# A change to a kernel

A Trainium2 kernel in raw Bass. Each change is traced through the code before it is run; then its result is given, and at the end why.

## The inputs

From the reference program:

~~~python
kernel_name = 'mk_gnn_resnorm_d2_gnn_r8_2baa54'
~~~

The reference program's inputs, by name, type and shape:

~~~text
x: float32 [12500, 128]
src: int32 [412500]
dst: int32 [412500]
edge_attr_4: float32 [412500, 4]
edge_attr_64: float32 [412500, 64]
node_vec1: float32 [12500, 1]
L0_gnn_W1: float32 [128, 128]
L0_gnn_b1: float32 [128]
L0_gnn_W2: float32 [128, 128]
L0_gnn_b2: float32 [128]
L1_gnn_W_sc0: float32 [32, 32]
L1_gnn_W_sc1: float32 [32, 32]
L1_gnn_W_l1_0: float32 [32, 32]
L1_gnn_W_l1_1: float32 [32, 32]
L1_gnn_W_fc1: float32 [64, 64]
L1_gnn_W_fc2: float32 [64, 128]
L1_gnn_W_l2_A0: float32 [32, 32]
L1_gnn_W_l2_B0: float32 [32, 32]
L1_gnn_W_l2_C1: float32 [32, 32]
L1_gnn_W_l2_D1: float32 [32, 32]
L1_gnn_W_l3_A: float32 [32, 1]
L1_gnn_W_l3_B: float32 [32, 1]
~~~

## The kernel

This version passes the check below. Parts that the changes do not touch are left out, as marked.

~~~python
from contextlib import ExitStack
import numpy as np
import concourse.bass as bass
from concourse import mybir
from concourse.alu_op_type import AluOpType as ALU
ACT = mybir.ActivationFunctionType
AX = mybir.AxisListType
F32 = mybir.dt.float32
BF16 = mybir.dt.bfloat16
I32 = mybir.dt.int32
P = 128
N = 12500
E = 412500
D = 128
MUL = 32
ES = 64
NB = -(-N // P)
TAIL = N - (NB - 1) * P
T = 8
GE = P * T
NG = -(-E // GE)
SLOTS = 8
# ... lines 23 to 27 left out
TC = -(-NG // P)
QB = 4
NQ = (NB - 1) // QB
PEELED = 8
AHEAD = 4
assert PEELED % AHEAD == 0 and NQ % AHEAD == 0
EPS = 1e-5
K_MSG = 1.679 / 8.0 / 4.0 / 8.0
K_DOT = K_MSG / 3.0 ** 0.5
K_F = 1.0 / 32.0 ** 0.5
# ... lines 38 to 60 left out
def staged_steps(engine, stages, slots=2):
    def round_of(i, slot):
        for k, stage in enumerate(stages):
            if stage is not None and (not isinstance(i, int) or 0 <= i - k <= NQ):
                last = isinstance(i, int) and i - k == NQ
# ... lines 66 to 82 left out
def later(g, n):
    return not isinstance(g, int) or g >= n
# ... lines 85 to 89 left out
class Bounds:
    def __init__(self, engine, name, c):
        self.engine, self.c = engine, c
        self.pairs = [[engine.alloc_register(f"{name}_{p}{i}") for i in range(4)] for p in "ab"]
    def load(self, g, pair):
        self.engine.load(self.pairs[pair], self.c.bounds[0:1, bass.ds(g * 2, 4)])
    def load_next(self, g, slot):
        if slot % 2 == 1 and (not isinstance(g, int) or g + 1 < NG):
            self.load(g + 1, (slot // 2 + 1) % 2)
# ... lines 99 to 255 stand in the diff
            return ctx.enter_context(nc.semaphore(name))
        xk = sb("h_x", [P, NB, D])
        src_i = sb("h_src", [HP, HC], I32)
        part_i = sb("h_part", [HP, HC], I32)
# ... lines 260 to 266 left out
        degree = sb("h_degree", [P, NB])
        root = sb("h_root", [P, NB])
        counts = ctx.enter_context(nc.psum_tensor("h_counts", [NB, 512], F32))
        turned = ctx.enter_context(nc.psum_tensor("h_turned", [P, 512], F32))
# ... lines 271 to 286 stand in the diff
                sp.dma_start(vec_rows[NB - 1:NB, 0:TAIL],
                             node_vec[(NB - 1) * P:N, :].rearrange("(b p) e -> b (p e)", b=1)).then_inc(landed, 16)
                for b0, k in pieces:
# ... lines 290 to 306 stand in the diff
                dve.wait_ge(split, 1)
                dve.tensor_copy(hi[:], part_i[:]).then_inc(split, 1)
                dve.wait_ge(split, 2)
                dve.tensor_scalar(part_i[:], src_i[:], P - 1, None, ALU.bitwise_and).then_inc(split, 1)
# ... lines 311 to 313 left out
                def chunk(i, b):
                    dve.tensor_tensor(one_hi[:, b], hi[:, None, bass.ds(i * HT, HT)].to_broadcast([HP, NB, HT]),
                                      iota_t[0:HP, 0:NB, :], ALU.is_equal)
                    dve.tensor_tensor(one_lo[:, b], lo[:, None, bass.ds(i * HT, HT)].to_broadcast([HP, P, HT]),
                                      iota_t[0:HP, :, :], ALU.is_equal).then_inc(hot, 1)
# ... lines 319 to 325 left out
                dve.tensor_copy(count_rows[:], counts[:, 0:P]).then_inc(rows_ready, 1)
                dve.wait_ge(turned_ready, 1)
                dve.tensor_scalar(degree[:], turned[:, 0:NB], 1.0, None, ALU.max).then_inc(degree_ready, 1)
                dve.tensor_copy(c.node_vec[:], turned[:, P:P + NB])
                dve.wait_ge(root_ready, 1)
# ... lines 331 to 345 stand in the diff
                    pe.wait_ge(hot, i + 1)
                    for t in range(HT):
                        mm = pe.matmul(counts[:, 0:P], one_hi[:, b, :, t], one_lo[:, b, :, t],
                                       start=first and t == 0, stop=last and t == HT - 1)
# ... lines 350 to 358 left out
                pe.wait_ge(landed, 32)
                pe.transpose(turned[:, 0:NB], count_rows[:], c.ident[0:NB, 0:NB])
                pe.transpose(turned[:, P:P + NB], vec_rows[:], c.ident[0:NB, 0:NB]).then_inc(turned_ready, 1)
def convolve_edges(nc, c, name, table, edges, acc, degree_row):
    ctx = ExitStack()
    with ctx:
        def sb(n, shape, dt=F32):
            return ctx.enter_context(nc.sbuf_tensor(f"{name}_{n}", shape, dt))
        def ps(n, sides=1):
            return ctx.enter_context(nc.psum_tensor(f"{name}_{n}", [P, sides, 512], F32))
        def sem(n):
            return ctx.enter_context(nc.semaphore(f"{name}_{n}"))
        ends = sb("ends", [P, SLOTS, 2 * T], I32)
        rows = sb("rows", [P, SLOTS, T, D])
        rel = sb("rel", [P, T])
        hot = sb("hot", [P, 2, T, P])
        iota = ps("iota")
        sums = ps("sums", 2)
        counts = ps("counts", 2)
# ... lines 378 to 380 left out
        cleared = sem("cleared")
# ... lines 382 to 385 left out
        with nc.Block() as block:
            @block.sync
            def _(sp):
                past_reg, landed_reg = sp.alloc_register(f"{name}_sp_past"), sp.alloc_register(f"{name}_sp_landed")
                def body(g, slot, r):
                    if later(g, SLOTS):
                        past = worked_out(sp, past_reg, g - (SLOTS - 1))
                        landed = worked_out(sp, landed_reg, r * (16 * T))
                        sp.wait_ge(groups_past, past)
                        sp.wait_ge(rows_landed[slot], landed)
# ... lines 396 to 399 left out
            def _(pool):
                landed_reg, past_reg = pool.alloc_register(f"{name}_pool_landed"), pool.alloc_register(f"{name}_pool_past")
                def body(g, slot, r):
                    landed = worked_out(pool, landed_reg, r * 16 + 16)
                    past = worked_out(pool, past_reg, g - (SLOTS - 2))
                    pool.wait_ge(ends_landed[0], 16)
                    pool.wait_ge(ends_landed[slot], landed)
# ... lines 407 to 415 left out
            def _(dve):
# ... lines 417 to 421 left out
                dve.tensor_copy(iota[:, 0, 0:P], c.iota[:]).then_inc(cleared, 1)
# ... lines 423 to 428 left out
                bounds = Bounds(dve, name + "_dve_bound", c)
# ... lines 430 to 435 left out
                def add_sums():
                    at = dve.snap(before, min_val=0, max_val=NB)
# ... lines 438 to 495 left out
def inward_degrees(nc, c, degree_row, degree_dram):
    ctx = ExitStack()
    with ctx:
        rows = ctx.enter_context(nc.sbuf_tensor("i_rows", [NB, P], F32))
# ... lines 500 to 502 left out
        stored, landed, turned_ready, degree_ready, root_ready, din_ready = [
            ctx.enter_context(nc.semaphore("i_" + n))
# ... lines 505 to 507 left out
            def _(sp):
                sp.dma_start(degree_dram.rearrange("(a b) p -> a (b p)", a=1),
                             degree_row[0:1, 0:NB, :].rearrange("a b p -> a (b p)")).then_inc(stored, 16)
                sp.wait_ge(stored, 16)
                sp.dma_start(rows[:], degree_dram).then_inc(landed, 16)
            @block.tensor
            def _(pe):
                pe.wait_ge(landed, 16)
                pe.transpose(turned[:, 0:NB], rows[:], c.ident[0:NB, 0:NB]).then_inc(turned_ready, 1)
            @block.scalar
            def _(act):
                act.wait_ge(degree_ready, 1)
                act.activation(root[:], degree[:], ACT.Sqrt).then_inc(root_ready, 1)
            @block.vector
            def _(dve):
                dve.wait_ge(turned_ready, 1)
                dve.tensor_scalar(degree[:], turned[:, 0:NB], 1.0, None, ALU.max).then_inc(degree_ready, 1)
                dve.wait_ge(root_ready, 1)
                dve.reciprocal(c.din[:], root[:]).then_inc(din_ready, 1)
                dve.wait_ge(din_ready, 1)
                dve.tensor_tensor(c.dinout[:], c.din[:], c.dout[:], ALU.mult)
def first_nodes(nc, c, acc, table):
    ctx = ExitStack()
# ... lines 531 to 535 left out
        agg_ready, prod_ready, bias_ready, made = [
            ctx.enter_context(nc.semaphore("n1_" + n)) for n in ("agg_ready", "prod_ready", "bias_ready", "made")]
        stored = [ctx.enter_context(nc.semaphore(f"n1_stored{i}")) for i in range(2)]
        with nc.Block() as block:
            @block.gpsimd
            def _(pool):
                def body(i, b, blocks):
                    if later(i, 2):
                        pool.wait_ge(made, i - 1)
                    k = len(blocks)
                    pool.tensor_tensor(bias[:, b, 0:k], c.b1[:, None, :].to_broadcast([P, k, D]),
                                       c.dout[:, bass.ds(i * QB, k), None].to_broadcast([P, k, D]),
                                       ALU.mult).then_inc(bias_ready, 1)
                node_steps(pool, body)
            @block.scalar
            def _(act):
                def body(i, b, blocks):
                    if later(i, 2):
                        act.wait_ge(prod_ready, i - 1)
                    act.activation(agg[:, b, 0:len(blocks)], acc[:, bass.ds(i * QB, len(blocks)), :],
                                   ACT.Copy).then_inc(agg_ready, 1)
                node_steps(act, body)
            @block.tensor
            def _(pe):
                def body(i, b, blocks):
                    pe.wait_ge(agg_ready, i + 1)
                    if later(i, 2):
                        pe.wait_ge(made, i - 1)
                    for j, n in enumerate(blocks):
                        mm = pe.matmul(prod[b][0:n, j, :], agg[:, b, j, 0:n], c.w1[:], start=True, stop=True)
                    mm.then_inc(prod_ready, 1)
                node_steps(pe, body)
# ... lines 568 to 581 left out
            def _(sp):
                def body(i, b, blocks):
                    sp.wait_ge(made, i + 1)
                    for p, s, rows in rows_of(table, i, blocks):
                        sp.dma_start(rows, out[p, b, s]).then_inc(stored[b], 16)
                node_steps(sp, body)
                for b in range(2):
                    sp.wait_ge(stored[b], 16 * stores_of(b))
# ... lines 590 to 593 left out
    def __init__(self, nc, ctx, name):
        sb = lambda n, shape: ctx.enter_context(nc.sbuf_tensor(name + n, shape, F32))
        self.stats = sb("stats", [P, QB, 6])
        self.mean_var = sb("mean_var", [P, 2, QB, 2])
        self.root = sb("root", [P, 2, QB])
        self.rstd = sb("rstd", [P, 2, QB])
        self.shift = sb("shift", [P, 2, QB])
        self.eps = sb("eps", [P, 1])
        self.reg = nc.vector.alloc_register(name + "stats_due")
    def semaphores(self, sem):
        self.set_up, self.stats_ready, self.var_ready, self.root_ready, self.rstd_ready, self.shift_ready = [
            sem(n) for n in ("norm_set_up", "stats_ready", "var_ready", "root_ready", "rstd_ready", "shift_ready")]
# ... lines 606 to 609 left out
    def statistics(self, dve, y, i, b, blocks):
        for j, n in enumerate(blocks):
            last = dve.bn_stats(self.stats[0:n, j, :], y[0:n, j])
        last.then_inc(self.stats_ready, 1)
        due = worked_out(dve, self.reg, i + 1)
        dve.wait_ge(self.set_up, 1)
        dve.wait_ge(self.stats_ready, due)
        for j, n in enumerate(blocks):
            last = dve.bn_aggr(self.mean_var[0:n, b, j, :], self.stats[0:n, j, :])
        last.then_inc(self.var_ready, 1)
    def take_root(self, act, i, b, blocks):
        act.wait_ge(self.var_ready, i + 1)
        if later(i, 2):
            act.wait_ge(self.rstd_ready, i - 1)
        act.activation(self.root[:, b, 0:len(blocks)], self.mean_var[:, b, 0:len(blocks), 1], ACT.Sqrt,
                       bias=self.eps[:, 0:1]).then_inc(self.root_ready, 1)
# ... lines 626 to 628 left out
    def invert_and_shift(self, dve, i, b, blocks):
        self.invert_root(dve, i, b, blocks)
        dve.wait_ge(self.rstd_ready, i + 1)
        k = len(blocks)
        dve.scalar_tensor_tensor(self.shift[:, b, 0:k], self.mean_var[:, b, 0:k, 0], -1.0, self.rstd[:, b, 0:k],
                                 ALU.mult, ALU.mult).then_inc(self.shift_ready, 1)
    def apply_scaled(self, act, y, out, i, b, blocks):
        act.wait_ge(self.shift_ready, i + 1)
        for j, n in enumerate(blocks):
            last = act.activation(out[0:n, j], y[0:n, j], ACT.Identity, bias=self.shift[0:n, b, j:j + 1],
                                  scale=self.rstd[0:n, b, j:j + 1])
        return last
# ... lines 641 to 647 left out
    ctx = ExitStack()
    with ctx:
        def sb(n, shape):
            return ctx.enter_context(nc.sbuf_tensor("n2_" + n, shape, F32))
        def sem(n):
            return ctx.enter_context(nc.semaphore("n2_" + n))
# ... lines 654 to 663 left out
        both = [ctx.enter_context(nc.psum_tensor(f"n2_both{b}", [P, QB, 2 * D], F32)) for b in range(2)]
# ... lines 665 to 668 left out
        landed = [sem(f"landed{i}") for i in range(AHEAD)]
# ... lines 670 to 674 left out
                def load(i, slot, blocks):
                    if later(i, AHEAD):
                        sp.wait_ge(xb_ready, i - (AHEAD - 1))
                    for p, sl, rows in rows_of(x, i, blocks):
                        sp.dma_start(xin[p, slot, sl], rows).then_inc(tail if blocks[-1] < P else landed[slot], 16)
# ... lines 680 to 778 left out
                def normalise(i, b, blocks):
                    s.invert_root(dve, i, b, blocks)
                    if later(i, 2):
                        dve.wait_ge(turned_ready, i - 1)
                        dve.wait_ge(x1_stored[b], (i - b) * 8)
                    s.apply(dve, y[:, b], x1[:, b], i, b, blocks).then_inc(x1_ready, 1)
                staged_steps(dve, [residual, normalise])
def product_edges(nc, c, table, edges, attr, scalars, acc_ad, acc_bc):
    ctx = ExitStack()
    with ctx:
        def sb(n, shape, dt=F32):
            return ctx.enter_context(nc.sbuf_tensor("t_" + n, shape, dt))
        def ps(n, shape=(P, 512)):
            return ctx.enter_context(nc.psum_tensor("t_" + n, list(shape), F32))
        def sem(n):
            return ctx.enter_context(nc.semaphore("t_" + n))
# ... lines 795 to 797 left out
        rows = sb("rows", [P, SLOTS, T, D])
# ... lines 799 to 813 left out
        loaded = [sem(f"loaded{i}") for i in range(SLOTS)]
        rows_landed = [sem(f"rows_landed{i}") for i in range(SLOTS)]
        groups_past, cleared, rel_ready, hot_ready, sums_ready, sums_added = [
            sem(n) for n in ("groups_past", "cleared", "rel_ready", "hot_ready", "sums_ready", "sums_added")]
# ... lines 818 to 821 left out
        with nc.Block() as block:
# ... lines 823 to 953 left out
            def _(dve):
# ... lines 955 to 963 left out
                bounds = Bounds(dve, "t_dve_bound", c)
# ... lines 965 to 970 left out
                LINKS = 5
                def add_sums():
                    at = dve.snap(before, min_val=0, max_val=NB)
                    of = dve.snap(side_before, min_val=0, max_val=1)
# ... lines 975 to 979 left out
                def messages(g, slot, r):
# ... lines 981 to 986 left out
                    base = g * LINKS
                    wide = [P, T, 3, MUL]
                    dve.wait_ge(loaded[slot], r * 48 + 48)
# ... lines 990 to 995 left out
                    dve.tensor_tensor(cg[:], w[:, :, 2 * MUL:3 * MUL], g0, ALU.mult).then_inc(chain_sem, 1)
# ... lines 997 to 1001 left out
                    dve.wait_ge(chain_sem, base + 3)
                    dve.tensor_tensor(dot[:], ge[:, :, 0], ge[:, :, 1], ALU.add).then_inc(chain_sem, 1)
# ... lines 1004 to 1006 left out
                    dve.wait_ge(chain_sem, base + 4)
                    dve.tensor_tensor(dot3[:], dot[:], ge[:, :, 2], ALU.add).then_inc(chain_sem, 1)
                    dve.wait_ge(chain_sem, base + 5)
                    dve.tensor_tensor(msg_bc[:, b, :, 0:MUL], w[:, :, 3 * MUL:4 * MUL], dot3[:], ALU.mult
                                      ).then_inc(msg_ready, 1)
                def body(g, slot, r):
                    first, past = bounds.of(slot)
                    messages(g, slot, r)
                    dve.wait_ge(loaded[slot], r * 48 + 48)
# ... lines 1016 to 1019 left out
                    with dve.Fori(first, past) as blk:
                        to = dve.snap(side, min_val=0, max_val=1)
# ... lines 1022 to 1032 left out
                        dve.tensor_scalar(rel[:], rel[:], float(-P), None, ALU.add).then_inc(rel_ready, 1)
# ... lines 1034 to 1036 left out
def last_nodes(nc, c, acc_ad, acc_bc, x1_dram, skip_dram, out_dram):
    ctx = ExitStack()
    with ctx:
        def sb(n, shape):
            return ctx.enter_context(nc.sbuf_tensor("n3_" + n, shape, F32))
        def sem(n):
            return ctx.enter_context(nc.semaphore("n3_" + n))
        W = D + 1
        agg = sb("agg", [P, 2, 2, QB, P])
        x1 = sb("x1", [P, AHEAD, QB, D])
# ... lines 1047 to 1053 stand in the diff
                                     "sin_arg", "cos", "sin", "sin_vec")]
        s = Norm(nc, ctx, "n3_")
        conv = [ctx.enter_context(nc.psum_tensor(f"n3_conv{b}", [P, 2, 512], F32)) for b in range(2)]
        agg_ready, conv_ready, conv_kept, angles, trig_ready, mix_ready, y_ready, out_ready, tail = [
            sem(n) for n in ("agg_ready", "conv_ready", "conv_kept", "angles", "trig_ready", "mix_ready",
                             "y_ready", "out_ready", "tail")]
        skip_turned = sem("skip_turned")
        s.semaphores(sem)
        landed = [sem(f"landed{i}") for i in range(AHEAD)]
        stored = [sem(f"stored{i}") for i in range(2)]
        with nc.Block() as block:
            @block.sync
            def _(sp):
                def load(i, slot, blocks):
                    if later(i, AHEAD):
                        sp.wait_ge(mix_ready, i - (AHEAD - 1))
                    for dst, src in ((x1, x1_dram), (skip, skip_dram)):
                        for p, sl, rows in rows_of(src, i, blocks):
                            sp.dma_start(dst[p, slot, sl], rows).then_inc(tail if blocks[-1] < P else landed[slot], 16)
                def store(i, slot, blocks):
                    b = slot % 2
                    sp.wait_ge(out_ready, i + 1)
                    for p, sl, rows in rows_of(out_dram, i, blocks):
                        sp.dma_start(rows, out[p, b, sl]).then_inc(stored[b], 16)
                staged_steps(sp, [load, None, None, None, None, store], AHEAD)
                for b in range(2):
                    sp.wait_ge(stored[b], 16 * stores_of(b))
            @block.scalar
            def _(act):
                def stage_sums(i, b, blocks):
# ... lines 1084 to 1086 left out
                    act.activation(agg[:, b, 0, 0:k], acc_ad[:, bass.ds(i * QB, k), :], ACT.Copy)
                    act.activation(agg[:, b, 1, 0:k], acc_bc[:, bass.ds(i * QB, k), :], ACT.Copy
                                   ).then_inc(agg_ready, 1)
                node_steps(act, stage_sums)
                act.wait_ge(angles, 9)
# ... lines 1092 to 1102 stand in the diff
                def mixed(i, slot, blocks):
                    b = slot % 2
                    if blocks[-1] < P:
                        pool.wait_ge(tail, 32 * len(blocks))
                        parts = [(slice(0, n), slice(j, j + 1)) for j, n in enumerate(blocks)]
                    else:
                        pool.wait_ge(landed[slot], (i - slot) * (32 // AHEAD) + 32)
# ... lines 1110 to 1112 left out
                    for p, sl in parts:
                        rows, k = p.stop, sl.stop - sl.start
                        last = pool.tensor_tensor(
                            turned_skip[p, sl], skip[p, slot, sl],
                            cos[p, bass.ds(i * QB + sl.start, k), None].to_broadcast([rows, k, D]), ALU.mult)
                    last.then_inc(skip_turned, 1)
# ... lines 1119 to 1121 left out
                    for p, sl in parts:
                        last = pool.tensor_tensor(mix[p, b, sl], turned_skip[p, sl], x1[p, slot, sl], ALU.add)
                    last.then_inc(mix_ready, 1)
                staged_steps(pool, [mixed], AHEAD)
            @block.tensor
            def _(pe):
                def body(i, b, blocks):
# ... lines 1129 to 1131 left out
                    for j, n in enumerate(blocks):
                        to = conv[b][0:n, j // 2, (j % 2) * W:(j % 2 + 1) * W]
# ... lines 1134 to 1138 left out
            def _(dve):
                dve.memset(raw[:], 0.0)
                s.clear(dve)
                def keep(i, b, blocks):
# ... lines 1143 to 1145 left out
                    for j, k, n in pairs:
                        both = conv[b][0:n, j // 2, (j % 2) * W:(j % 2 + k) * W].rearrange("p (k w) -> p k w", k=k)
                        dve.tensor_copy(acc_ad[0:n, bass.ds(i * QB + j, k), :], both[:, :, 0:D])
                        last = dve.tensor_copy(raw[0:n, bass.ds(i * QB + j, k)], both[:, :, D])
                    last.then_inc(conv_kept, 1)
# ... lines 1151 to 1158 left out
                link(4, dve.scalar_tensor_tensor(r1[:], whole[:], -TAU_A, angle[:], ALU.mult, ALU.add))
                link(5, dve.scalar_tensor_tensor(r2[:], whole[:], -TAU_B, r1[:], ALU.mult, ALU.add))
                link(6, dve.scalar_tensor_tensor(r3[:], whole[:], -TAU_C, r2[:], ALU.mult, ALU.add))
                link(7, dve.scalar_tensor_tensor(fold[:], r3[:], -1.0, r3[:], ALU.mult, ALU.max))
                link(8, dve.tensor_scalar(cos_arg[:], fold[:], -1.0, PI / 2, ALU.mult, ALU.add))
# ... lines 1164 to 1184 stand in the diff
    bounds_dram = dram("bounds_dram", [TC * P, 2], I32)
    base_dram = dram("base_dram", [TC * P])
    degree_dram = dram("degree_dram", [NB, P])
    table_0, table_1, table_2 = (dram(f"table_{i}", [N, D]) for i in range(3))
# ... lines 1189 to 1192 left out
    ctx = ExitStack()
    with ctx:
        def sb(name, shape, dt=F32):
            return ctx.enter_context(nc.sbuf_tensor(name, shape, dt))
        c = Kept()
        c.iota = sb("c_iota", [P, P])
        c.ident = sb("c_ident", [P, P])
        c.one_row = sb("c_one_row", [P, 1])
        c.w1, c.w2 = sb("c_w1", [D, D]), sb("c_w2", [D, D])
        c.b1, c.b2 = sb("c_b1", [P, D]), sb("c_b2", [P, D])
        c.w_node = sb("c_w_node", [D, 2 * D])
        c.w_ad, c.w_bc = sb("c_w_ad", [P, D + 1]), sb("c_w_bc", [P, D + 1])
        c.w_fc1 = sb("c_w_fc1", [2 * ES, 2 * ES])
        c.w_fc2 = sb("c_w_fc2", [2 * ES, 2 * P])
        c.bounds = sb("c_bounds", [1, TC * P * 2], I32)
# ... lines 1208 to 1216 stand in the diff
                inward_degrees(nc, c, degree_row, degree_dram)
            first_nodes(nc, c, acc, table_1)
            convolve_edges(nc, c, "c2", table_1, edges, acc, None)
            second_nodes(nc, c, x, acc, x1_dram, table_2, skip_dram)
        with nc.sbuf_tensor("acc_ad", [D, NB + 1, P], F32) as acc_ad, \
                nc.sbuf_tensor("acc_bc", [D, NB + 1, P], F32) as acc_bc:
# ... lines 1223 to 1227 left out
def kernel(**inputs):
    import concourse.bacc as bacc
    from concourse.bass_utils import run_bass_kernel_spmd
    src, dst = np.asarray(inputs["src"]), np.asarray(inputs["dst"])
# ... lines 1232 to 1235 left out
    dst_groups = np.concatenate([dst[:full], far, dst[full:]]).reshape(NG, GE)
# ... lines 1237 to 1249 left out
    node_vec = given("node_vec1", inputs["node_vec1"])
# ... lines 1251 to 1255 left out
~~~

## The check

Each version is built for the chip and then run in the instruction-level simulator with its race detector on. The run must end, and the outputs must be finite and agree with the reference within bounds. A version can fail by a data race, a semaphore race, a deadlock, NaN or inf, wrong values, a read of memory that it has not written, or a refusal by the build. The simulator fills memory that was never written with NaN and refuses most reads of bytes that still belong to an earlier tile.

## Change 1, to the kernel above

~~~diff
--- before.py
+++ after.py
@@ -99,157 +99,158 @@
     def of(self, slot):
         pair = self.pairs[slot // 2 % 2]
         return pair[slot % 2 * 2], pair[slot % 2 * 2 + 1]
-def constants(nc, c, w):
-    ctx = ExitStack()
-    with ctx:
+class Constants:
+    def __init__(self, nc, ctx, c, w):
+        self.c, self.w, self.n_loads = c, w, 0
         def sb(name, shape, dt=F32):
             return ctx.enter_context(nc.sbuf_tensor(name, shape, dt))
         def sem(name):
             return ctx.enter_context(nc.semaphore(name))
-        iota_i = sb("iota_i", [P, P], I32)
-        col_i = sb("col_i", [P, 1], I32)
-        col = sb("col", [P, 1])
-        vec_i = sb("vec_i", [P, 3, MUL], I32)
-        vec_hit = sb("vec_hit", [P, 3, MUL])
-        vec_mask = sb("vec_mask", [P, 3])
-        quad_i = sb("quad_i", [P, 4], I32)
-        quad_ge = sb("quad_ge", [P, 4])
-        quad_mask = sb("quad_mask", [P, 4])
-        w_f = sb("w_f", [P, MUL])
-        w_sc = sb("w_sc", [P, MUL])
-        w_ad = sb("w_ad", [P, MUL])
-        w_bc = sb("w_bc", [P, MUL])
-        l3 = sb("l3", [P, 2])
-        loaded = sem("weights_loaded")
-        iotas = sem("iotas_made")
-        cleared = sem("weights_cleared")
-        made = sem("masks_made")
-        n_loads = [0]
-        with nc.Block() as block:
-            @block.gpsimd
-            def _(pool):
-                pool.iota(iota_i[:], [[1, P]], base=0, channel_multiplier=0).then_inc(iotas, 1)
-                pool.iota(col_i[:], [[1, 1]], base=0, channel_multiplier=1).then_inc(iotas, 1)
-                pool.iota(vec_i[:], [[1, 3], [3, MUL]], base=MUL, channel_multiplier=-1).then_inc(iotas, 1)
-                pool.iota(quad_i[:], [[-MUL, 4]], base=0, channel_multiplier=1).then_inc(iotas, 1)
-            @block.sync
-            def _(sp):
-                def load(dst, src):
-                    n_loads[0] += 1
-                    sp.dma_start(dst, src).then_inc(loaded, 16)
-                load(c.w1[:], w["L0_gnn_W1"])
-                load(c.w2[:], w["L0_gnn_W2"])
-                load(c.b1[:], w["L0_gnn_b1"].partition_broadcast(P))
-                load(c.b2[:], w["L0_gnn_b2"].partition_broadcast(P))
-                load(w_f[0:MUL, :], w["L1_gnn_W_l1_0"])
-                load(w_sc[0:MUL, :], w["L1_gnn_W_sc0"])
-                for dst, name in ((w_f, "L1_gnn_W_l1_1"), (w_sc, "L1_gnn_W_sc1")):
-                    src = w[name]
-                    load(dst[MUL:P, :], bass.AP(tensor=src.tensor, offset=src.offset,
-                                                ap=[[MUL, MUL], [0, 3], [1, MUL]]))
-                load(w_ad[0:MUL, :], w["L1_gnn_W_l2_A0"])
-                load(w_bc[0:MUL, :], w["L1_gnn_W_l2_B0"])
-                for k in range(3):
-                    rows = slice(MUL * (k + 1), MUL * (k + 2))
-                    load(w_ad[rows, :], w["L1_gnn_W_l2_D1"])
-                    load(w_bc[rows, :], w["L1_gnn_W_l2_C1"])
-                sp.wait_ge(cleared, 1)
-                load(l3[0:MUL, 0:1], w["L1_gnn_W_l3_A"])
-                load(l3[0:MUL, 1:2], w["L1_gnn_W_l3_B"])
-                for i in range(2):
-                    half = slice(ES * i, ES * (i + 1))
-                    load(c.w_fc1[half, half], w["L1_gnn_W_fc1"])
-                    for to, at in enumerate((0, 2, 1, 3)):
-                        load(c.w_fc2[half, P * i + MUL * to:P * i + MUL * (to + 1)],
-                             w["L1_gnn_W_fc2"][:, MUL * at:MUL * (at + 1)])
-            @block.vector
-            def _(dve):
-                dve.memset(l3[:], 0.0)
-                dve.memset(c.w_fc1[:], 0.0)
-                dve.memset(c.w_fc2[:], 0.0).then_inc(cleared, 1)
-                dve.memset(c.one_row[:], 1.0)
-                dve.wait_ge(iotas, 4)
-                dve.tensor_copy(c.iota[:], iota_i[:]).then_inc(made, 1)
-                dve.tensor_copy(col[:], col_i[:]).then_inc(made, 1)
-                dve.tensor_scalar(vec_hit[:], vec_i[:], 0.0, None, ALU.is_equal).then_inc(made, 1)
-                dve.tensor_scalar(quad_ge[:], quad_i[:], 0.0, None, ALU.is_ge).then_inc(made, 1)
-                dve.wait_ge(made, 4)
-                dve.tensor_scalar(c.ident[:], c.iota[:], col[:, 0:1], None, ALU.is_equal)
-                dve.tensor_reduce(vec_mask[:], vec_hit[:], AX.X, ALU.add).then_inc(made, 1)
-                dve.scalar_tensor_tensor(quad_mask[:], quad_i[:], float(MUL), quad_ge[:],
-                                         ALU.is_lt, ALU.mult).then_inc(made, 1)
-                dve.wait_ge(made, 6)
-                dve.wait_ge(loaded, 16 * n_loads[0])
-                dve.tensor_scalar(c.w_node[:, 0:MUL], w_f[:], quad_mask[:, 0:1], K_F, ALU.mult, ALU.mult)
-                dve.tensor_scalar(c.w_node[:, D:D + MUL], w_sc[:], quad_mask[:, 0:1], K_F, ALU.mult, ALU.mult)
-                for k in range(3):
-                    at = MUL * (k + 1)
-                    out = slice(MUL + k, D, 3)
-                    dve.tensor_scalar(c.w_node[:, at:at + MUL], w_f[:], vec_mask[:, k:k + 1], K_F,
-                                      ALU.mult, ALU.mult)
-                    dve.tensor_scalar(c.w_node[:, D + MUL + k:2 * D:3], w_sc[:], vec_mask[:, k:k + 1], K_F,
-                                      ALU.mult, ALU.mult)
-                    dve.tensor_scalar(c.w_ad[:, out], w_ad[:], quad_mask[:, k + 1:k + 2], K_MSG,
-                                      ALU.mult, ALU.mult)
-                    dve.tensor_scalar(c.w_bc[:, out], w_bc[:], quad_mask[:, k + 1:k + 2], K_MSG,
-                                      ALU.mult, ALU.mult)
-                dve.tensor_scalar(c.w_ad[:, 0:MUL], w_ad[:], quad_mask[:, 0:1], K_MSG, ALU.mult, ALU.mult)
-                dve.tensor_scalar(c.w_bc[:, 0:MUL], w_bc[:], quad_mask[:, 0:1], K_DOT, ALU.mult, ALU.mult)
-                dve.tensor_scalar(c.w_ad[:, D:D + 1], l3[:, 0:1], 0.1 * K_MSG, None, ALU.mult)
-                dve.tensor_scalar(c.w_bc[:, D:D + 1], l3[:, 1:2], 0.1 * K_DOT, None, ALU.mult)
-def bounds_table(nc, c, dst_groups, bounds_dram, base_dram):
-    ctx = ExitStack()
-    with ctx:
+        self.iota_i = sb("iota_i", [P, P], I32)
+        self.col_i = sb("col_i", [P, 1], I32)
+        self.col = sb("col", [P, 1])
+        self.vec_i = sb("vec_i", [P, 3, MUL], I32)
+        self.vec_hit = sb("vec_hit", [P, 3, MUL])
+        self.vec_mask = sb("vec_mask", [P, 3])
+        self.quad_i = sb("quad_i", [P, 4], I32)
+        self.quad_ge = sb("quad_ge", [P, 4])
+        self.quad_mask = sb("quad_mask", [P, 4])
+        self.w_f = sb("w_f", [P, MUL])
+        self.w_sc = sb("w_sc", [P, MUL])
+        self.w_ad = sb("w_ad", [P, MUL])
+        self.w_bc = sb("w_bc", [P, MUL])
+        self.l3 = sb("l3", [P, 2])
+        self.loaded = sem("weights_loaded")
+        self.iotas = sem("iotas_made")
+        self.cleared = sem("weights_cleared")
+        self.made = sem("masks_made")
+    def make_iotas(self, pool):
+        pool.iota(self.iota_i[:], [[1, P]], base=0, channel_multiplier=0).then_inc(self.iotas, 1)
+        pool.iota(self.col_i[:], [[1, 1]], base=0, channel_multiplier=1).then_inc(self.iotas, 1)
+        pool.iota(self.vec_i[:], [[1, 3], [3, MUL]], base=MUL, channel_multiplier=-1).then_inc(self.iotas, 1)
+        pool.iota(self.quad_i[:], [[-MUL, 4]], base=0, channel_multiplier=1).then_inc(self.iotas, 1)
+    def load(self, sp):
+        c, w = self.c, self.w
+        def load(dst, src):
+            self.n_loads += 1
+            sp.dma_start(dst, src).then_inc(self.loaded, 16)
+        load(c.w1[:], w["L0_gnn_W1"])
+        load(c.w2[:], w["L0_gnn_W2"])
+        load(c.b1[:], w["L0_gnn_b1"].partition_broadcast(P))
+        load(c.b2[:], w["L0_gnn_b2"].partition_broadcast(P))
+        load(self.w_f[0:MUL, :], w["L1_gnn_W_l1_0"])
+        load(self.w_sc[0:MUL, :], w["L1_gnn_W_sc0"])
+        for dst, name in ((self.w_f, "L1_gnn_W_l1_1"), (self.w_sc, "L1_gnn_W_sc1")):
+            src = w[name]
+            load(dst[MUL:P, :], bass.AP(tensor=src.tensor, offset=src.offset,
+                                        ap=[[MUL, MUL], [0, 3], [1, MUL]]))
+        load(self.w_ad[0:MUL, :], w["L1_gnn_W_l2_A0"])
+        load(self.w_bc[0:MUL, :], w["L1_gnn_W_l2_B0"])
+        for k in range(3):
+            rows = slice(MUL * (k + 1), MUL * (k + 2))
+            load(self.w_ad[rows, :], w["L1_gnn_W_l2_D1"])
+            load(self.w_bc[rows, :], w["L1_gnn_W_l2_C1"])
+        sp.wait_ge(self.cleared, 1)
+        load(self.l3[0:MUL, 0:1], w["L1_gnn_W_l3_A"])
+        load(self.l3[0:MUL, 1:2], w["L1_gnn_W_l3_B"])
+        for i in range(2):
+            half = slice(ES * i, ES * (i + 1))
+            load(c.w_fc1[half, half], w["L1_gnn_W_fc1"])
+            for to, at in enumerate((0, 2, 1, 3)):
+                load(c.w_fc2[half, P * i + MUL * to:P * i + MUL * (to + 1)],
+                     w["L1_gnn_W_fc2"][:, MUL * at:MUL * (at + 1)])
+    def make_masks(self, dve):
+        c = self.c
+        dve.memset(self.l3[:], 0.0)
+        dve.memset(c.w_fc1[:], 0.0)
+        dve.memset(c.w_fc2[:], 0.0).then_inc(self.cleared, 1)
+        dve.memset(c.one_row[:], 1.0)
+        dve.wait_ge(self.iotas, 4)
+        dve.tensor_copy(c.iota[:], self.iota_i[:]).then_inc(self.made, 1)
+        dve.tensor_copy(self.col[:], self.col_i[:]).then_inc(self.made, 1)
+        dve.tensor_scalar(self.vec_hit[:], self.vec_i[:], 0.0, None, ALU.is_equal).then_inc(self.made, 1)
+        dve.tensor_scalar(self.quad_ge[:], self.quad_i[:], 0.0, None, ALU.is_ge).then_inc(self.made, 1)
+        dve.wait_ge(self.made, 4)
+        dve.tensor_scalar(c.ident[:], c.iota[:], self.col[:, 0:1], None, ALU.is_equal)
+        dve.tensor_reduce(self.vec_mask[:], self.vec_hit[:], AX.X, ALU.add).then_inc(self.made, 1)
+        dve.scalar_tensor_tensor(self.quad_mask[:], self.quad_i[:], float(MUL), self.quad_ge[:],
+                                 ALU.is_lt, ALU.mult).then_inc(self.made, 1)
+    def scale_weights(self, dve):
+        c = self.c
+        dve.wait_ge(self.made, 6)
+        dve.wait_ge(self.loaded, 16 * self.n_loads)
+        dve.tensor_scalar(c.w_node[:, 0:MUL], self.w_f[:], self.quad_mask[:, 0:1], K_F, ALU.mult, ALU.mult)
+        dve.tensor_scalar(c.w_node[:, D:D + MUL], self.w_sc[:], self.quad_mask[:, 0:1], K_F, ALU.mult, ALU.mult)
+        for k in range(3):
+            at = MUL * (k + 1)
+            out = slice(MUL + k, D, 3)
+            dve.tensor_scalar(c.w_node[:, at:at + MUL], self.w_f[:], self.vec_mask[:, k:k + 1], K_F,
+                              ALU.mult, ALU.mult)
+            dve.tensor_scalar(c.w_node[:, D + MUL + k:2 * D:3], self.w_sc[:], self.vec_mask[:, k:k + 1], K_F,
+                              ALU.mult, ALU.mult)
+            dve.tensor_scalar(c.w_ad[:, out], self.w_ad[:], self.quad_mask[:, k + 1:k + 2], K_MSG,
+                              ALU.mult, ALU.mult)
+            dve.tensor_scalar(c.w_bc[:, out], self.w_bc[:], self.quad_mask[:, k + 1:k + 2], K_MSG,
+                              ALU.mult, ALU.mult)
+        dve.tensor_scalar(c.w_ad[:, 0:MUL], self.w_ad[:], self.quad_mask[:, 0:1], K_MSG, ALU.mult, ALU.mult)
+        dve.tensor_scalar(c.w_bc[:, 0:MUL], self.w_bc[:], self.quad_mask[:, 0:1], K_DOT, ALU.mult, ALU.mult)
+        dve.tensor_scalar(c.w_ad[:, D:D + 1], self.l3[:, 0:1], 0.1 * K_MSG, None, ALU.mult)
+        dve.tensor_scalar(c.w_bc[:, D:D + 1], self.l3[:, 1:2], 0.1 * K_DOT, None, ALU.mult)
+class BoundsTable:
+    def __init__(self, nc, ctx, c, dst_groups, bounds_dram, base_dram):
+        self.nc = nc
+        self.c, self.dst_groups, self.bounds_dram, self.base_dram = c, dst_groups, bounds_dram, base_dram
         def sb(name, shape, dt=F32):
             return ctx.enter_context(nc.sbuf_tensor(name, shape, dt))
         def sem(name):
             return ctx.enter_context(nc.semaphore(name))
-        dst = sb("bt_dst", [P, TC, GE], I32)
-        least = sb("bt_least", [P, TC], I32)
-        most = sb("bt_most", [P, TC], I32)
-        most_in = sb("bt_most_in", [P, TC], I32)
-        most_block = sb("bt_most_block", [P, TC], I32)
-        bounds = sb("bt_bounds", [P, TC, 2], I32)
-        base = sb("bt_base", [P, TC])
-        landed = sem("bt_landed")
-        step = sem("bt_step")
-        stored = sem("bt_stored")
-        done = sem("bt_back")
-        counts = [min(P, NG - P * i) for i in range(TC)]
-        with nc.Block() as block:
-            @block.sync
-            def _(sp):
-                for i, n in enumerate(counts):
-                    sp.dma_start(dst[0:n, i, :], dst_groups[P * i:P * i + n, :]).then_inc(landed, 16)
-                sp.wait_ge(step, 7)
-                with nc.allow_non_contiguous_dma(reason="a table of a few numbers per partition"):
-                    sp.dma_start(bounds_dram.rearrange("(c p) e -> p c e", p=P), bounds[:]).then_inc(stored, 16)
-                    sp.dma_start(base_dram.rearrange("(c p) -> p c", p=P), base[:]).then_inc(stored, 16)
-                sp.wait_ge(stored, 32)
-                sp.dma_start(c.bounds[:], bounds_dram.rearrange("(a g) e -> a (g e)", a=1)).then_inc(done, 16)
-                sp.dma_start(c.base[:], base_dram.partition_broadcast(P)).then_inc(done, 16)
-                sp.wait_ge(done, 32)
-            @block.vector
-            def _(dve):
-                dve.memset(least[:], 0)
-                dve.memset(most[:], 0).then_inc(step, 1)
-                dve.wait_ge(step, 1)
-                dve.wait_ge(landed, 16 * TC)
-                for i, n in enumerate(counts):
-                    dve.tensor_reduce(least[0:n, i:i + 1], dst[0:n, i, :], AX.X, ALU.min)
-                    last = dve.tensor_reduce(most[0:n, i:i + 1], dst[0:n, i, :], AX.X, ALU.max)
-                last.then_inc(step, 1)
-                dve.wait_ge(step, 2)
-                dve.tensor_scalar(most_in[:], most[:], float(NB * P - 1), None, ALU.min).then_inc(step, 1)
-                dve.tensor_scalar(bounds[:, :, 0], least[:], 7, None, ALU.arith_shift_right).then_inc(step, 1)
-                dve.wait_ge(step, 4)
-                dve.tensor_scalar(most_block[:], most_in[:], 7, None, ALU.arith_shift_right).then_inc(step, 1)
-                dve.wait_ge(step, 5)
-                dve.tensor_scalar(bounds[:, :, 1], most_block[:], 1.0, None, ALU.add).then_inc(step, 1)
-                dve.tensor_scalar(base[:], bounds[:, :, 0], float(P), None, ALU.mult).then_inc(step, 1)
-def first_table(nc, c, x, src, node_vec, table):
+        self.dst = sb("bt_dst", [P, TC, GE], I32)
+        self.least = sb("bt_least", [P, TC], I32)
+        self.most = sb("bt_most", [P, TC], I32)
+        self.most_in = sb("bt_most_in", [P, TC], I32)
+        self.most_block = sb("bt_most_block", [P, TC], I32)
+        self.bounds = sb("bt_bounds", [P, TC, 2], I32)
+        self.base = sb("bt_base", [P, TC])
+        self.landed = sem("bt_landed")
+        self.step = sem("bt_step")
+        self.stored = sem("bt_stored")
+        self.done = sem("bt_back")
+        self.counts = [min(P, NG - P * i) for i in range(TC)]
+    def load(self, sp):
+        for i, n in enumerate(self.counts):
+            sp.dma_start(self.dst[0:n, i, :], self.dst_groups[P * i:P * i + n, :]).then_inc(self.landed, 16)
+    def store(self, sp):
+        c = self.c
+        sp.wait_ge(self.step, 7)
+        with self.nc.allow_non_contiguous_dma(reason="a table of a few numbers per partition"):
+            sp.dma_start(self.bounds_dram.rearrange("(c p) e -> p c e", p=P), self.bounds[:]).then_inc(self.stored, 16)
+            sp.dma_start(self.base_dram.rearrange("(c p) -> p c", p=P), self.base[:]).then_inc(self.stored, 16)
+        sp.wait_ge(self.stored, 32)
+        sp.dma_start(c.bounds[:], self.bounds_dram.rearrange("(a g) e -> a (g e)", a=1)).then_inc(self.done, 16)
+        sp.dma_start(c.base[:], self.base_dram.partition_broadcast(P)).then_inc(self.done, 16)
+        sp.wait_ge(self.done, 32)
+    def work_out(self, dve):
+        dve.memset(self.least[:], 0)
+        dve.memset(self.most[:], 0).then_inc(self.step, 1)
+        dve.wait_ge(self.step, 1)
+        dve.wait_ge(self.landed, 16 * TC)
+        for i, n in enumerate(self.counts):
+            dve.tensor_reduce(self.least[0:n, i:i + 1], self.dst[0:n, i, :], AX.X, ALU.min)
+            last = dve.tensor_reduce(self.most[0:n, i:i + 1], self.dst[0:n, i, :], AX.X, ALU.max)
+        last.then_inc(self.step, 1)
+        dve.wait_ge(self.step, 2)
+        dve.tensor_scalar(self.most_in[:], self.most[:], float(NB * P - 1), None, ALU.min).then_inc(self.step, 1)
+        dve.tensor_scalar(self.bounds[:, :, 0], self.least[:], 7, None, ALU.arith_shift_right).then_inc(self.step, 1)
+        dve.wait_ge(self.step, 4)
+        dve.tensor_scalar(self.most_block[:], self.most_in[:], 7, None, ALU.arith_shift_right).then_inc(self.step, 1)
+        dve.wait_ge(self.step, 5)
+        dve.tensor_scalar(self.bounds[:, :, 1], self.most_block[:], 1.0, None, ALU.add).then_inc(self.step, 1)
+        dve.tensor_scalar(self.base[:], self.bounds[:, :, 0], float(P), None, ALU.mult).then_inc(self.step, 1)
+def first_table(nc, c, w, x, src, dst_groups, node_vec, table, bounds_dram, base_dram):
     ctx = ExitStack()
     with ctx:
+        consts = Constants(nc, ctx, c, w)
+        bounds = BoundsTable(nc, ctx, c, dst_groups, bounds_dram, base_dram)
         def sb(name, shape, dt=F32):
             return ctx.enter_context(nc.sbuf_tensor(name, shape, dt))
         def sem(name):
@@ -271,16 +272,20 @@
         src_landed, landed, x_landed, cleared, split, hot, hot_used, rows_ready, turned_ready = [
             sem("h_" + n) for n in ("src_landed", "landed", "x_landed", "cleared", "split", "hot", "hot_used",
                                     "rows_ready", "turned_ready")]
-        degree_ready, root_ready, dout_ready, scaled, stored = [
-            sem("h_" + n) for n in ("degree_ready", "root_ready", "dout_ready", "scaled", "stored")]
+        degree_ready, root_ready, dout_ready, dve_scaled, pool_scaled, act_scaled, stored = [
+            sem("h_" + n) for n in ("degree_ready", "root_ready", "dout_ready", "dve_scaled", "pool_scaled",
+                                    "act_scaled", "stored")]
         XP = NB // 4
         pieces = [(i * XP, min(XP, NB - 1 - i * XP)) for i in range(-(-(NB - 1) // XP))]
+        by_dve, by_pool, by_act = (0, 1, 4), (2,), (3,)
         def rows(dram, b0, k):
             return dram[b0 * P:(b0 + k) * P, :].rearrange("(s p) d -> p s d", p=P)
         with nc.Block() as block:
             @block.sync
             def _(sp):
                 sp.dma_start(src_i[:], src.rearrange("(p c) -> p c", p=HP)).then_inc(src_landed, 16)
+                bounds.load(sp)
+                consts.load(sp)
                 sp.wait_ge(cleared, 2)
                 sp.dma_start(vec_rows[0:NB - 1, :],
                              node_vec[0:(NB - 1) * P, :].rearrange("(b p) e -> b (p e)", p=P)).then_inc(landed, 16)
@@ -290,17 +295,30 @@
                     sp.dma_start(xk[:, b0:b0 + k, :], rows(x, b0, k)).then_inc(x_landed, 16)
                 sp.dma_start(xk[0:TAIL, NB - 1, :], x[(NB - 1) * P:N, :]).then_inc(x_landed, 16)
                 for n, (b0, k) in enumerate(pieces):
-                    sp.wait_ge(scaled, n + 1)
+                    for by, scaled in ((by_dve, dve_scaled), (by_pool, pool_scaled), (by_act, act_scaled)):
+                        if n in by:
+                            sp.wait_ge(scaled, by.index(n) + 1)
                     sp.dma_start(rows(table, b0, k), xk[:, b0:b0 + k, :]).then_inc(stored, 16)
                 sp.dma_start(table[(NB - 1) * P:N, :], xk[0:TAIL, NB - 1, :]).then_inc(stored, 16)
+                bounds.store(sp)
                 sp.wait_ge(stored, 16 * (len(pieces) + 1))
             @block.gpsimd
             def _(pool):
+                consts.make_iotas(pool)
+                pool.wait_ge(consts.iotas, 4)
                 pool.memset(vec_rows[96:NB, :], 0.0).then_inc(cleared, 1)
                 pool.wait_ge(cleared, 1)
                 pool.memset(xk[:, NB - 1, :], 0.0).then_inc(cleared, 1)
+                pool.wait_ge(dout_ready, 1)
+                pool.wait_ge(x_landed, 16 * (len(pieces) + 1))
+                for n in by_pool:
+                    b0, k = pieces[n]
+                    pool.tensor_tensor(xk[:, b0:b0 + k, :], xk[:, b0:b0 + k, :],
+                                       c.dout[:, b0:b0 + k, None].to_broadcast([P, k, D]), ALU.mult
+                                       ).then_inc(pool_scaled, 1)
             @block.vector
             def _(dve):
+                consts.make_masks(dve)
                 dve.tensor_copy(iota_t[:], c.iota[:, :, None].to_broadcast([P, P, HT]))
                 dve.wait_ge(src_landed, 16)
                 dve.tensor_scalar(part_i[:], src_i[:], 7, None, ALU.arith_shift_right).then_inc(split, 1)
@@ -331,15 +349,25 @@
                 dve.reciprocal(c.dout[:], root[:]).then_inc(dout_ready, 1)
                 dve.wait_ge(dout_ready, 1)
                 dve.wait_ge(x_landed, 16 * (len(pieces) + 1))
-                for n, (b0, k) in enumerate(pieces):
+                for n in by_dve:
+                    b0, k = pieces[n]
                     k += b0 + k == NB - 1
                     dve.tensor_tensor(xk[:, b0:b0 + k, :], xk[:, b0:b0 + k, :],
                                       c.dout[:, b0:b0 + k, None].to_broadcast([P, k, D]), ALU.mult
-                                      ).then_inc(scaled, 1)
+                                      ).then_inc(dve_scaled, 1)
+                bounds.work_out(dve)
+                consts.scale_weights(dve)
             @block.scalar
             def _(act):
                 act.wait_ge(degree_ready, 1)
                 act.activation(root[:], degree[:], ACT.Sqrt).then_inc(root_ready, 1)
+                act.wait_ge(dout_ready, 1)
+                act.wait_ge(x_landed, 16 * (len(pieces) + 1))
+                for n in by_act:
+                    b0, k = pieces[n]
+                    for b in range(b0, b0 + k):
+                        last = act.activation(xk[:, b, :], xk[:, b, :], ACT.Copy, scale=c.dout[:, b:b + 1])
+                    last.then_inc(act_scaled, 1)
             @block.tensor
             def _(pe):
                 def chunk(i, b, first, last):
@@ -1047,7 +1075,7 @@
         skip = sb("skip", [P, AHEAD, QB, D])
         turned_skip = sb("turned_skip", [P, QB, D])
         mix = sb("mix", [P, 2, QB, D])
-        y = sb("y", [P, 2, QB, D])
+        y = sb("y", [P, AHEAD, QB, D])
         out = sb("out", [P, 2, QB, D])
         raw, angle, turns, whole, r1, r2, r3, fold, cos_arg, sin_arg, cos, sin, sin_vec = [
             sb(n, [P, NB]) for n in ("raw", "angle", "turns", "whole", "r1", "r2", "r3", "fold", "cos_arg",
@@ -1092,11 +1120,12 @@
                 act.activation(cos[:], cos_arg[:], ACT.Sin).then_inc(trig_ready, 1)
                 act.activation(sin[:], sin_arg[:], ACT.Sin).then_inc(trig_ready, 1)
                 act.wait_ge(s.set_up, 1)
-                def normalise(i, b, blocks):
+                def normalise(i, slot, blocks):
+                    b = slot % 2
                     if later(i, 2):
                         act.wait_ge(stored[b], (i - b) * 8)
-                    s.apply_scaled(act, y[:, b], out[:, b], i, b, blocks).then_inc(out_ready, 1)
-                staged_steps(act, [lambda i, b, blocks: s.take_root(act, i, b, blocks), normalise])
+                    s.apply_scaled(act, y[:, slot], out[:, b], i, b, blocks).then_inc(out_ready, 1)
+                staged_steps(act, [lambda i, slot, blocks: s.take_root(act, i, slot % 2, blocks), normalise], AHEAD)
             @block.gpsimd
             def _(pool):
                 pool.wait_ge(trig_ready, 2)
@@ -1164,21 +1193,24 @@
                 link(9, dve.tensor_scalar(sin_arg[:], r3[:], SINE_END, -SINE_END, ALU.min, ALU.max))
                 dve.wait_ge(trig_ready, 2)
                 link(10, dve.tensor_tensor(sin_vec[:], sin[:], c.node_vec[:], ALU.mult))
-                def residual(i, b, blocks):
+                def residual(i, slot, blocks):
+                    b = slot % 2
                     dve.wait_ge(mix_ready, i + 1)
-                    if later(i, 2):
-                        dve.wait_ge(out_ready, i - 1)
+                    if later(i, AHEAD):
+                        dve.wait_ge(out_ready, i - (AHEAD - 1))
                     for j, n in enumerate(blocks):
                         at = bass.ds(i * QB + j, 1)
-                        last = dve.scalar_tensor_tensor(y[0:n, b, j], acc_ad[0:n, at, :].rearrange("p a d -> p (a d)"),
+                        last = dve.scalar_tensor_tensor(y[0:n, slot, j], acc_ad[0:n, at, :].rearrange("p a d -> p (a d)"),
                                                         sin_vec[0:n, at], mix[0:n, b, j], ALU.mult, ALU.add)
                     last.then_inc(y_ready, 1)
                     dve.wait_ge(s.set_up, 1)
                     dve.wait_ge(y_ready, i + 1)
-                    s.statistics(dve, y[:, b], i, b, blocks)
-                def normalise(i, b, blocks):
-                    s.invert_and_shift(dve, i, b, blocks)
-                staged_steps(dve, [residual, normalise])
+                    s.statistics(dve, y[:, slot], i, b, blocks)
+                def normalise(i, slot, blocks):
+                    if later(i, 2):
+                        dve.wait_ge(out_ready, i - 1)
+                    s.invert_and_shift(dve, i, slot % 2, blocks)
+                staged_steps(dve, [residual, normalise], AHEAD)
 def gnn_kernel(nc, x, edges, dst_groups, src, attr, scalars, node_vec, w, out):
     def dram(name, shape, dt=F32):
         return nc.dram_tensor(name, shape, dt, kind="Internal").ap()
@@ -1208,9 +1240,7 @@
         c.base = sb("c_base", [P, TC * P])
         c.node_vec = sb("c_node_vec", [P, NB])
         c.dout, c.din, c.dinout = sb("c_dout", [P, NB]), sb("c_din", [P, NB]), sb("c_dinout", [P, NB])
-        constants(nc, c, w)
-        bounds_table(nc, c, dst_groups, bounds_dram, base_dram)
-        first_table(nc, c, x, src, node_vec, table_0)
+        first_table(nc, c, w, x, src, dst_groups, node_vec, table_0, bounds_dram, base_dram)
         with nc.sbuf_tensor("acc_0", [D, NB + 1, P], F32) as acc:
             with nc.sbuf_tensor("degree_row", [1, NB + 1, P], F32) as degree_row:
                 convolve_edges(nc, c, "c1", table_0, edges, acc, degree_row)
~~~

### Trace

1. The diff, hunk by hunk.
   - `constants` becomes class `Constants`, with `make_iotas`, `load`, `make_masks` and `scale_weights`. The buffers and semaphores (`loaded`, `iotas`, `cleared`, `made`) keep their shapes.
   - `bounds_table` becomes class `BoundsTable`, with `load`, `store` and `work_out`; semaphores `landed`, `step`, `stored`, `done`.
   - `first_table` builds both and runs all of it in one Block. `scaled` is split into `dve_scaled`, `pool_scaled`, `act_scaled`, and the pieces of `xk` are shared among three engines.
   - `last_nodes`: `y` goes from 2 slots to `AHEAD` = 4. ACT's and DVE's `staged_steps` now run with `AHEAD`, and the waits on `out_ready` move.
   - `gnn_kernel`: two calls are removed and the arguments of `first_table` are extended.

2. Constants of the run. N = 12500 gives NB = 98 and TAIL = 12500 - 12416 = 84. NG = 403, TC = 4, NQ = 97 // 4 = 24. XP = 24, so `pieces` = (0,24), (24,24), (48,24), (72,24), (96,1).

3. Coverage of `xk`. DVE takes pieces 0, 1 and 4. For piece 4, `k += b0 + k == NB - 1` makes k = 2, blocks 96 and 97. Pool takes piece 2 (blocks 48 to 71), ACT piece 3 (72 to 95). All 98 blocks are scaled once, in disjoint ranges.

4. Can SP store a piece before it is scaled? n=0 waits `dve_scaled` 1, n=1 waits 2, n=2 waits `pool_scaled` 1, n=3 waits `act_scaled` 1, n=4 waits `dve_scaled` 3 (`by.index(4) + 1`). The tail store reads block 97, which piece 4 scaled. ACT's 24 activations increment only on the last, but the Trainium skill's page on PSUM calls ScalarE's queue strict FIFO, and the increment fires at completion of that last one. Each semaphore has one incrementing engine, so no wait can be met by a different increment.

5. Are the inputs of the new scalers ready? Pool and ACT both wait `dout_ready` 1, attached to `dve.reciprocal(c.dout[:], root[:])`, then `x_landed` 96, the sum of all six loads of `xk`. Pool's own memset of block 97 precedes the loads through `sp.wait_ge(cleared, 2)`. Nothing reads `c.dout` or `xk` early.

6. Operand rules. Pool's `tensor_tensor` has SBUF operands only. ACT's `ACT.Copy` takes `scale=c.dout[:, b:b + 1]`, a [P, 1] operand; the skill's ScalarE page allows scale as a per-partition pointer and lists copying among that engine's work. The bias stays at its default. Whether the builder takes a pointer scale with Copy is not printed; no stated rule forbids it, and a small doubt remains.

7. Merged constants: who reads them inside the same Block now?
   - `dve.tensor_copy(iota_t[:], c.iota...)` follows `dve.wait_ge(self.made, 4)`, whose first increment is the copy that wrote `c.iota`. This same-engine read has its semaphore.
   - `pe.transpose(..., c.ident[0:NB, 0:NB])` reads `c.ident`, written by a DVE `tensor_scalar` without an increment. PE also reads `count_rows`, written much later on DVE with `rows_ready`. The line where PE waits `rows_ready` is left out, but the transpose needs it already. PE's printed `pe.wait_ge(hot, i + 1)` also sits on increments from DVE instructions behind the `c.ident` write and behind waits on `split`. So the write precedes the transposes.
   - `iota_t` is read by `chunk` after the waits on `split`, which come from later DVE instructions.

8. Build-time count: `16 * self.n_loads` is taken when the vector body is traced. `consts.load(sp)` is traced earlier, in `block.sync`. The count is 4+2+2+2+6+2+2+8 = 28, so the wait is 448 and the loads total 448.

9. Could the merged queues deadlock?
   - SP: src, bounds loads, weight loads, wait `consts.cleared` (DVE's opening memsets, which wait for nothing), then wait `cleared` 2 from Pool.
   - Pool: iotas, wait on its own four, two memsets.
   - DVE: waits four iotas, then `src_landed`, issued first by SP.
   - Then SP loads `vec_rows` and `xk`, and PE and ACT proceed to `dout_ready`. Pool, ACT and DVE scale independently.
   - SP's stores wait on those scalers only, then `bounds.store` waits `step` 7, which DVE reaches after its scaling; `bounds.landed` 64 came from SP's early loads. The waits on `step` are for 1, 2, 4, 5, 7, and its seven increments are all DVE.
   
   No cycle appears.

10. The removed blocks: `c.bounds` and `c.base` are read in later blocks; `store` ends with `sp.wait_ge(self.done, 32)` before the Block closes. `scale_weights` writes `c.w_node`, `c.w_ad` and `c.w_bc` after waits on `made` 6 and `loaded` 448, still in the Block. `l3`, `c.w_fc1` and `c.w_fc2` memsets precede their loads through `cleared`.

11. Space. `first_table` grows by about 18 KiB (16 KiB of it `bt_dst`); its total cannot be formed, as HP, HC and HT are left out. In `last_nodes`, `y` grows by 4096 bytes: accumulators 101376 + kept about 14.4 KB + local about 48 KB is near 164 KB, well inside 208 KiB.

12. `last_nodes`, reuse of `y`. DVE round i runs residual(i), then normalise(i-1). Residual(4) writes slot 0 after `out_ready` ≥ 1, so ACT's normalise(0) has read it. Residual(13) uses slot 1 after `out_ready` ≥ 10: normalise(9) done. Residual(24) uses slot 0 after 21: normalise(20) done. ACT reads `y[:, slot]` with the same i, and statistics reads `y[:, slot]` after `y_ready` i+1.

13. The Norm buffers still have two slots; does the weakened wait expose them?
   - `shift[b]` and `rstd[b]`: DVE normalise(i) now waits `out_ready` i-1 before `invert_and_shift`, so apply_scaled(i-2), their last reader, is done. For i=2 that is 1, for i=24 it is 23.
   - `mean_var[b]`: residual(i) writes it with `bn_aggr`. ACT's take_root(i-2) is its cross-engine reader. DVE normalise(i-2) ran in round i-1 and needed that root; the wait inside `invert_root` is in left-out lines, unchanged. DVE's own `shift` read comes before in its queue, and `dve.wait_ge(y_ready, i + 1)`, whose increment sits on a later DVE instruction than that read, covers it before `bn_aggr`.
   - `root[b]`: take_root(i) waits `rstd_ready` i-1.
   - `b = slot % 2` matches i's parity, since 4 is even.

   The moved wait closes the suspicion.

14. Progress there. In round i DVE needs `out_ready` i-3, then, in normalise(i-1), `out_ready` i-2, that is ACT normalise(i-3) in ACT round i-2. That needs var_ready i-1 (residual(i-2), done) and shift_ready i-2 (normalise(i-3), done in DVE round i-2). ACT also needs store(i-5) for `out`; SP reaches it after load(i), which waits mixed(i-4). Pool's waits 1110-1112 and 1119-1121 are left out; nothing printed makes a cycle.

15. Weighing. No buffer, count or order printed shows a fault. The riskiest new access is DVE's overwrite of `rstd`/`shift` while ACT may apply them, closed by `dve.wait_ge(out_ready, i - 1)` in normalise. Next is PE's `c.ident`, closed by the later DVE increments. Residual doubts are a build refusal (Copy with a pointer scale, space in `first_table`, registers for the longer unrolled DVE loop). The forecast is a pass.

Verdict before the run: it passes the check (chance of passing: 87 in 100).

### Result

The version passed the check.

## Why change 1 passed

A near version failed with a data race:

~~~text
RaceCondition: Serialization hazard (Pool instruction with Q7 core 6 writing SBUF partitions 96-111 then Pool instruction with Q7 core 0 writing SBUF partitions 96-111): the earlier instruction is Pool instruction #9 and engine Pool is only synchronized with Pool instructions through #4 when the current instruction issues; two Q7 cores both reading, or both writing, the same 16 SBUF partitions at the same time can corrupt data and hang the Pool engine (seen on trn2 hardware). Make the Pool engine wait for the earlier instruction's completion before it issues the current one.
Earlier instruction:
[cut]
~~~

From that version to this one:

~~~diff
--- before.py
+++ after.py
@@ -306,4 +306,5 @@
             def _(pool):
                 consts.make_iotas(pool)
+                pool.wait_ge(consts.iotas, 4)
                 pool.memset(vec_rows[96:NB, :], 0.0).then_inc(cleared, 1)
                 pool.wait_ge(cleared, 1)
~~~

The easiest place to break is the Pool queue of `first_table`, where the iotas now stand directly before `pool.memset(vec_rows[96:NB, :], 0.0)`. An iota over 128 partitions starts at partition 0, so Q7 core 6 writes partitions 96-111. The memset starts at partition 96, so core 0 writes there (96 and 97, as NB = 98). The two write different buffers, but both use the same 16 SBUF partitions.

The message states the deciding rule: two cores both writing the same 16 partitions at once can corrupt data and hang the Pool engine. The Trainium skill's GPSIMD page adds that consecutive Pool instructions are no barrier between cores.

In this version `pool.wait_ge(consts.iotas, 4)` holds the memset until all four iotas have completed. The near version lacks exactly that line, and its run stopped with core 6 then core 0 on 96-111. The pair is likely the last iota, `quad_i`, and that memset; the message is cut before it names them.

In the kernel before the change the iotas stood in the separate Block of `constants`. The next overlap, `vec_rows` against `xk[:, NB - 1, :]`, is held by `pool.wait_ge(cleared, 1)`. A run on the chip: not run.

The trace in hindsight. The forecast was right, but no step decided this risk. Step 9 lists "iotas, wait on its own four, two memsets" only while looking for deadlock. It does not ask why Pool waits on its own increments, and step 15 ranks `rstd`/`shift` and `c.ident` as riskiest instead.



Recounted: 28 weight loads give 448, six `xk` loads give 96, `step` reaches 7, and normalise(24) waits 23.

The result settles for this build and simulator the doubts of steps 6, 11 and 15: Copy with a pointer scale, space and registers. Steps 7, 13 and 14 rested partly on left-out lines (the `rows_ready` wait, `invert_root`, Pool's waits).

To carry over. When Pool work from separate Blocks is merged into one queue, compare the start partitions of its Pool instructions, not only of neighbours: if they differ and different cores both read or both write the same 16 partitions, a wait that covers the earlier one's completion or an explicit drain must stand between them, even for unrelated buffers.
